# A change to a kernel

A Trainium2 kernel in raw Bass. Each change is traced through the code before it is run; then its result is given, and at the end why.

## The inputs

From the reference program:

~~~python
kernel_name = 'mk_vit_tower_d2_tok_img1024_r4_640e9c'
~~~

The reference program's inputs, by name, type and shape:

~~~text
x: float32 [64, 3, 128, 128]
L0_tok_W1: float32 [768, 256]
L0_tok_b1: float32 [256]
L0_tok_W2: float32 [256, 256]
L0_tok_b2: float32 [256]
L0_attn_Wq: float32 [256, 1024]
L0_attn_Wk: float32 [256, 1024]
L0_attn_Wv: float32 [256, 1024]
L0_attn_Wo: float32 [1024, 256]
L0_ffn_sh_gate: float32 [256, 128]
L0_ffn_sh_up: float32 [256, 128]
L0_ffn_sh_down: float32 [128, 256]
L0_ffn_r_gate: float32 [7, 256, 128]
L0_ffn_r_up: float32 [7, 256, 128]
L0_ffn_r_down: float32 [7, 128, 256]
L0_ffn_w_r: float32 [256, 7]
L0_ffn_b_r: float32 [7]
L0_ffn_routing_bias: float32 [7]
L1_attn_wq: float32 [256, 64]
L1_attn_bq: float32 [64]
L1_attn_wqc: float32 [64, 128]
L1_attn_bqc: float32 [128]
L1_attn_wqr: float32 [256, 128]
L1_attn_bqr: float32 [128]
L1_attn_wkv: float32 [256, 64]
L1_attn_bkv: float32 [64]
L1_attn_wkr: float32 [256, 128]
L1_attn_bkr: float32 [128]
L1_attn_wkc: float32 [64, 128]
L1_attn_bkc: float32 [128]
L1_attn_wv: float32 [64, 256]
L1_attn_bv: float32 [256]
L1_attn_wo: float32 [256, 256]
L1_attn_bo: float32 [256]
L1_ffn_router_weight: float32 [16, 256]
L1_ffn_router_bias: float32 [16]
L1_ffn_w_gate: float32 [16, 128, 256]
L1_ffn_w_up: float32 [16, 128, 256]
L1_ffn_w_down: float32 [16, 256, 128]
~~~

## The kernel

This version passes the check below. Parts that the changes do not touch are left out, as marked.

~~~python
import math
from contextlib import ExitStack
import numpy as np
import concourse.bass as bass
from concourse import mybir
F32 = mybir.dt.float32
F32R = mybir.dt.float32r
BF16 = mybir.dt.bfloat16
ALU = mybir.AluOpType
ACT = mybir.ActivationFunctionType
AX = mybir.AxisListType
P = 128
D = 256
KD = D // P
IMAGES = 64
SEQ = 64
TOKENS = IMAGES * SEQ
TILE = 512
TILES = TOKENS // TILE
BLOCKS = TOKENS // P
CH = TILE // P
IMG_T = TILE // SEQ
PATCH = 3 * 16 * 16
KP = PATCH // P
EPS = 1e-5
NEG = -1e30
HEADS = 16
PAIRS = HEADS // 2
DK0 = 64
DK1 = D // HEADS
QKV0 = HEADS * DK0
HB0 = QKV0 // P
INNER = 128
# ... lines 34 to 39 stand in the diff
CHUNKS0 = ((0, 12), (12, 24), (24, 32))
MOVES0 = (("weights", 0), ("scatter", 0), ("scatter", 1), ("scatter", 2), ("gather", 0), ("gather", 1), ("gather", 2))
OWN_FROM0 = 8
CHUNKS = ((0, 8), (8, 20), (20, 28), (28, 32))
MOVES = (("scatter", 0), ("scatter", 1), ("gather", 0), ("scatter", 2), ("gather", 1), ("scatter", 3), ("gather", 2), ("gather", 3))
E0, E1 = 8, 16
SPLIT_EXPERTS = E0 + E1
GROUPS, GROUP_K = 4, 2
ROW = D + E1
DVE_BN = 6
def is_first(i):
    return isinstance(i, int) and i == 0
def at_least(eng, sem, value):
    if not isinstance(value, int) or value > 0:
        eng.wait_ge(sem, value)
def hold(eng, sem, value):
    eng.wait_ge(sem, value)
    eng.nop(nofuse=True)
def looped(eng, n, body):
    body(0)
    with eng.Fori(1, n - 1) as i:
        body(i)
    body(n - 1, last=True)
def row_statistics(dve, core, st, stats, step, block, count):
    for c in range(count):
        last = dve.bn_stats(st[:, c, :], core.h[:, bass.ds(block + c, 1), :].rearrange("p a n -> p (a n)"))
    last.then_inc(stats, 1)
    hold(dve, stats, 3 * step + 1)
    for c in range(count):
        last = dve.bn_aggr(st[:, c, 0:2], st[:, c, :])
    last.then_inc(stats, 1)
    dve.wait_ge(stats, 3 * step + 2)
    dve.tensor_scalar(core.mv[:, bass.ds(block, count), :], st[:, :, 0:2], 1.0, None, ALU.mult).then_inc(stats, 1)
def product3(eng, out, lhs, rhs, start=True, stop=True, skip=False):
    terms = ((0, 0), (0, 1), (1, 0))
    for n, (a, b) in enumerate(terms):
        mm = eng.matmul(out, lhs[a], rhs[b], start=start and n == 0, stop=stop and n == len(terms) - 1, skip_group_check=skip)
    return mm
def both_values(nc, two, most):
    _, values = nc.values_load_multi_w_load_instructions(two, engines=(mybir.EngineType.PE,), min_val=0, max_val=most)
    return values
class Core:
    def __init__(self, nc, ctx, dram):
        self.nc, self.ctx, self.dram = nc, ctx, dram
        self.early, self.spent = None, []
        sb = self.sb
        self.h = sb(ctx, "h", [P, BLOCKS, D])
        self.mv = sb(ctx, "mv", [P, BLOCKS, 2])
        self.var_eps, self.rstd = sb(ctx, "var_eps", [P, BLOCKS]), sb(ctx, "rstd", [P, BLOCKS])
        self.xn0 = sb(ctx, "xn0", [P, CH, ROW])
        self.ident = sb(ctx, "ident", [P, P])
        self.ident_bf = sb(ctx, "ident_bf", [P, P], BF16)
        self.mask = sb(ctx, "mask", [P, SEQ])
        self.mask_bf = sb(ctx, "mask_bf", [P, TILE], BF16)
        self.steps = sb(ctx, "steps", [P, P])
        self.before_bf = sb(ctx, "before_bf", [P, P], BF16)
        self.ones_bf = sb(ctx, "ones_bf", [P, P], BF16)
        widths = (E0, E1)
        self.wr = [[sb(ctx, f"wr_{part}{i}", [P, KD, n], F32R) for part in ("hi", "lo")] for i, n in enumerate(widths)]
        self.bias = [[sb(ctx, f"router_bias{i}{j}", [P, n]) for j in range(2)] for i, n in enumerate(widths)]
        self.norm = Norm(self)
    def sb(self, ctx, name, shape, dt=F32):
        return ctx.enter_context(self.nc.sbuf_tensor(name, shape, dt))
    def ps(self, ctx, name, shape):
        return ctx.enter_context(self.nc.psum_tensor(name, shape, F32))
    def sem(self, name):
        if self.early is None:
            return self.ctx.enter_context(self.nc.semaphore(name))
        self.spent.append(self.early.enter_context(self.nc.semaphore(name)))
        return self.spent[-1]
    def clear_spent(self, pool):
        numbers = sorted(handle.num for handle in self.spent)
        assert numbers == list(range(numbers[0], numbers[-1] + 1))
        pool.sem_clear(range(numbers[0], numbers[-1] + 1))
def patch_phase(core, stages, w_qk):
    nc, d = core.nc, core.dram
    with ExitStack() as ctx:
        sb = lambda name, shape, dt=F32: core.sb(ctx, "pa_" + name, shape, dt)
        sem = lambda name: core.sem("pa_" + name)
# ... lines 119 to 317 left out
class Pairs:
    def __init__(self, chunks, rooms):
# ... lines 320 to 333 left out
        self.chunk_end = [max(i for i in self.of_move if self.order[i][1] == c) for c in range(len(chunks))]
# ... lines 335 to 338 left out
def shared_phase(core, experts, width, top_k, chunks, moves, combine_step, next_w):
# ... lines 340 to 343 left out
    rooms = [most_blocks(count * P, top_k, real) for count in counts]
    count, room = max(counts), max(rooms)
    plan = Pairs(chunks, rooms)
    total = len(plan.order) + 3
    groups = [(c, first) for c, (low, high) in enumerate(chunks) for first in range(low, high, 2)]
    LOADS, STORES = 4, 2
    with ExitStack() as ctx:
# ... lines 351 to 356 left out
        xt = [[sb(f"xt_{part}{i}", [P, KD * 2 * P], F32R) for i in range(2)] for part in ("hi", "lo")]
        gated = [sb(f"gated{i}", [P, 2, INNER]) for i in range(2)]
        hid = [[sb(f"hid_{part}{i}", [P, 2 * P], F32R) for i in range(2)] for part in ("hi", "lo")]
        y = [sb(f"y{i}", [P, 2, D]) for i in range(STORES)]
        yg = [xn[:, 2 * top_k * i:2 * top_k * (i + 1), :] for i in range(RING)]
        comb_, scores_, vals_, above_, equal_, rank_, sel_, restart_ = (
            sb(n, [P, count, width]) for n in ("comb", "scores", "vals", "above", "equal", "rank", "sel", "restart"))
        restart_e_ = {n: sb(f"restart_e{n}", [P, width, n]) for n in sorted(set(counts))}
        inc_, slot_ = sb("inc", [P, width * count]), rank_[:].rearrange("p b e -> p (b e)")
        sel_bf_ = sb("sel_bf", [P, width * count], BF16)
        top_, tally_ = sb("top", [P, count, 8]), sb("tally", [P, count])
        nblk, cum, base, ones = (sb(n, [P, width]) for n in ("nblk", "cum", "base", "ones"))
        starts = sb("starts", [P, count])
        big = sb("big", [P, max(count * top_k * width, room * width)])
        weight = sb("weight", [P, BLOCKS, top_k])
        row_of = sb("row_of", [P, BLOCKS, top_k], mybir.dt.int32)
        expert_f = sb("expert_f", [1, room])
        expert_at = sb("expert_at", [1, len(chunks), room], mybir.dt.int32)
        st = sb("st", [P, CH, DVE_BN])
        p_xt, p_gu, p_y = ([core.ps(ctx, name + f"p_{n}{i}", [P, TILE]) for i in range(2)] for n in ("xt", "gu", "y"))
        p_ht, p_small = core.ps(ctx, name + "p_ht", [P, TILE]), core.ps(ctx, name + "p_small", [P, TILE])
        p_lg = p_small[:, 0:2 * width]
        p_rank_, p_tot_ = (p_small[:, at:at + width * count] for at in (2 * width, 2 * width + width * count))
        norm = core.norm
        consts, w_first, w_here = sem("consts"), sem("w_first"), sem("w_here")
        xn_done, turned, xt_hi, xt_lo, projected = (sem(n) for n in ("xn_done", "turned", "xt_hi_done", "xt_lo_done", "projected"))
        logits, biased, sig, route, sel_ready, ranked, routed, known = (
            sem(n) for n in ("logits", "biased", "sig", "route", "sel_ready", "ranked", "routed", "known"))
        silu, valued, hid_turned, hid_hi, hid_lo, down, y_out, y_added = (
            sem(n) for n in ("silu", "valued", "hid_turned", "hid_hi_done", "hid_lo_done", "down", "y_out", "y_added"))
        scattered = [sem(f"scattered{c}") for c in range(len(chunks))]
        loaded = [sem(f"loaded{i}") for i in range(LOADS)]
        y_stored = [sem(f"y_stored{i}") for i in range(STORES)]
        gathered = [sem(f"gathered{i}") for i in range(RING)]
        rounds, combined = sem("rounds"), sem("combined")
        next_here, next_split, stats = [sem("next_here0"), sem("next_here1")], sem("next_split"), sem("stats")
        burst, pace, chosen_in = (10, 10, 1), (1, 1, 2), 5
        def own_rows(n):
            return core.xn0[:, n, 0:D] if n < CH else xn[:, n - CH, :]
        def own_block(i):
            _, c, j = plan.order[i]
            return chunks[c][0] + 2 * j
        block = ctx.enter_context(nc.Block())
        @block.sync
        def _(sp):
            for first in range(experts - 1, -1, -1):
                for part in range(2):
                    sp.dma_start(w[part][:, first * WCOLS:(first + 1) * WCOLS].bitcast(F32), d["we_parts"][part, first])\
                        .then_inc(w_first if first == real else w_here, 16)
            def load(x):
                _, c, j = plan.order[plan.of_move[x]]
                if j == 0:
                    sp.wait_ge(scattered[c], 16 * counts[c] * top_k)
                if x >= LOADS:
                    sp.wait_ge(turned, plan.of_move[x - LOADS] + 1)
                sp.dma_start(moved[x % LOADS][:], d["rows0"][c][2 * P * j:2 * P * (j + 1)].rearrange("(b p) n -> p b n", p=P))\
                    .then_inc(loaded[x % LOADS], 16)
            def store(x):
                _, c, j = plan.order[plan.of_move[x]]
                sp.wait_ge(y_out, x + 1)
                sp.dma_start(d["results0"][c][2 * P * j:2 * P * (j + 1)].rearrange("(b p) n -> p b n", p=P), y[x % STORES][:])\
                    .then_inc(y_stored[x % STORES], 16)
            for x in range(-LOADS, len(plan.of_move) + 3):
                if 0 <= x + LOADS < len(plan.of_move):
                    load(x + LOADS)
                if 0 <= x - 3 < len(plan.of_move):
                    store(x - 3)
        @block.gpsimd
        def _(pool):
            pool.memset(restart_[:], 1.0)
            for part in restart_e_.values():
                pool.memset(part[:], 1.0)
            pool.memset(ones[:], 1.0)
            pool.memset(vals_[:], -1.0).then_inc(consts, 1)
            pool.wait_ge(consts, 1)
            pool.memset(restart_[:, :, 0:1], 0.0)
            for part in restart_e_.values():
                last = pool.memset(part[:, :, 0:1], 0.0)
            last.then_inc(consts, 1)
# ... lines 436 to 443 stand in the diff
                                                oob_is_err=False).then_inc(scattered[c], 16)
            def gather(c):
                if c == 0:
                    for sent in range(sum(high <= CH + 2 * top_k * RING or low < CH + 2 * top_k * RING for low, high in chunks)):
                        pool.wait_ge(scattered[sent], 16 * counts[sent] * top_k)
                for i in range(STORES):
                    pool.wait_ge(y_stored[i], 16 * sum(x % STORES == i for x in range(plan.moves_in[c])))
                for g, (of, first) in enumerate(groups):
                    if of != c:
# ... lines 453 to 458 stand in the diff
                                                    in_=d["results0"][c][0:rooms[c] * P],
                                                    in_offset=bass.IndirectOffsetOnAxis(ap=row_of[:, first + n, k:k + 1], axis=0),
                                                    bounds_check=rooms[c] * P - 1, oob_is_err=False).then_inc(gathered[g % RING], 16)
            for move, c in moves:
                if move == "scatter":
                    scatter(c)
                elif move == "gather":
                    gather(c)
                else:
                    split_pieces(pool, *next_w, d["wa1"], 4, next_here, next_split)
        @block.scalar
        def _(act):
            def turned_high(i):
                act.wait_ge(turned, i + 1)
                if i >= 2:
                    act.wait_ge(projected, i - 1)
                act.copy(xt[0][i % 2][:], p_xt[i % 2][:]).then_inc(xt_hi, 1)
            def gate(i):
                h = i
                act.wait_ge(projected, i + 1)
                if h >= 2:
                    act.wait_ge(hid_turned, h - 1)
                act.activation(gated[h % 2][:], p_gu[h % 2][:].rearrange("p (b n) -> p b n", n=2 * INNER)[:, :, 0:INNER], ACT.Silu)\
                   .then_inc(silu, 1)
            def hidden_high(i):
                h = i
                act.wait_ge(hid_turned, h + 1)
                if h >= 2:
                    act.wait_ge(down, h - 1)
                act.copy(hid[0][h % 2][:], p_ht[:, 0:2 * P]).then_inc(hid_hi, 1)
            def result(i):
                h, x = i, plan.moves[i]
                act.wait_ge(down, h + 1)
                if x >= STORES:
                    act.wait_ge(y_stored[x % STORES], 16 * (x // STORES))
                act.copy(y[x % STORES][:].rearrange("p b n -> p (b n)"), p_y[h % 2][:]).then_inc(y_out, 1)
            for s in range(total):
                for i in plan.steps(0, s):
                    turned_high(i)
                for i in plan.steps(1, s):
                    gate(i)
                for i in plan.steps(2, s):
                    hidden_high(i)
                for i in plan.steps(3, s):
                    if not plan.is_own[i]:
                        result(i)
                if s == 2:
                    norm.root(act, norm.LATE)
                for c in range(len(chunks)):
                    if s == plan.last_own[c] + 1:
                        act.wait_ge(biased, c + 1)
                        act.activation(scores_[:, 0:counts[c]], comb_[:, 0:counts[c]], ACT.Sigmoid).then_inc(sig, 1)
            norm.root(act, norm.EARLY)
        @block.vector
        def _(dve):
            then = Chain(dve, route)
            flat = lambda a: a.rearrange("p b e -> p (b e)")
            def normalise_pair(i):
                n = own_block(i)
                for m in (n, n + 1):
                    last = dve.tensor_scalar(own_rows(m), core.h[:, m, :], core.mv[:, m, 0:1], core.rstd[:, m:m + 1],
                                             ALU.subtract, ALU.mult)
                last.then_inc(xn_done, 1)
            def turned_low(i):
                dve.wait_ge(xt_hi, i + 1)
                dve.tensor_tensor(xt[1][i % 2][:], p_xt[i % 2][:], xt[0][i % 2][:].bitcast(F32), ALU.subtract).then_inc(xt_lo, 1)
            def take_logits(i):
                at = 2 * plan.order[i][2]
                dve.wait_ge(projected, i + 1)
                dve.tensor_tensor(comb_[:, at:at + 2, :], p_lg.rearrange("p (b e) -> p b e", e=width),
                                  bias[0][:].rearrange("p (b e) -> p b e", b=1).broadcast_to([P, 2, width]), ALU.add).then_inc(logits, 1)
            def hidden_values(i):
                h = i
                dve.wait_ge(silu, h + 1)
                up = p_gu[h % 2][:].rearrange("p (b n) -> p b n", n=2 * INNER)[:, :, INNER:2 * INNER]
                dve.tensor_tensor(gated[h % 2][:], gated[h % 2][:], up, ALU.mult).then_inc(valued, 1)
            def hidden_low(i):
                h = i
# ... lines 537 to 547 left out
            def routing(c):
# ... lines 549 to 551 left out
                wide, choices = [P, count, width], [P, count, top_k, width]
                top, tally = top_[:, 0:count], tally_[:, 0:count]
                inc, slot, p_rank, p_tot = (of_expert(part, c) for part in (inc_, slot_, p_rank_, p_tot_))
                of_block = lambda a: a.rearrange("p (b e) -> p b e", e=1).broadcast_to(wide)
                def maxima(of, start, end):
                    for n in range(start, end):
                        last = dve.max(top[:, n, :], of[:, n, :])
                    then(last)
                dve.wait_ge(logits, plan.owns[plan.last_own[c]] + 1)
                dve.tensor_tensor(comb, comb, bias[1][:].rearrange("p (c n) -> p c n", c=1).broadcast_to(wide), ALU.add).then_inc(biased, 1)
                yield
                dve.wait_ge(sig, c + 1)
                then(dve.tensor_copy(vals[:, :, 0:real], scores[:, :, 0:real]))
                maxima(vals, 0, count // 2)
                yield
                maxima(vals, count // 2, count)
                kth = top[:, :, top_k - 1:top_k].broadcast_to(wide)
                dve.tensor_tensor(above, vals, kth, ALU.is_gt)
                then(dve.tensor_tensor(equal, vals, kth, ALU.is_equal))
                yield
                then(dve.tensor_reduce(tally, above, AX.X, ALU.add))
                then(dve.tensor_tensor_scan(flat(rank), flat(restart), flat(equal), 0.0, ALU.mult, ALU.add))
                then(dve.tensor_tensor(rank, rank, of_block(tally), ALU.add))
                yield
                then(dve.tensor_scalar(rank, rank, float(top_k), None, ALU.is_le))
                then(dve.tensor_tensor(equal, equal, rank, ALU.mult))
                then(dve.tensor_tensor(sel, equal, above, ALU.add))
                dve.tensor_copy(of_expert(sel_bf_, c), sel.rearrange("p b e -> p e b")).then_inc(sel_ready, 1)
                yield
                dve.wait_ge(ranked, c + 1)
                then(dve.tensor_tensor_scan(flat(inc), flat(restart_e), flat(p_tot), 0.0, ALU.mult, ALU.add))
                each = starts[:, 0:count].rearrange("p (e b) -> p e b", e=1).broadcast_to([P, width, count])
                then(dve.tensor_tensor(slot, inc[:, :, count - 1:count].broadcast_to([P, width, count]), each, ALU.is_gt))
                then(dve.tensor_reduce(nblk[:], slot, AX.X, ALU.add))
                yield
                then(dve.tensor_tensor(inc, inc, p_tot, ALU.subtract))
                then(dve.tensor_tensor_scan(cum[:], ones[:], nblk[:], 0.0, ALU.mult, ALU.add))
                then(dve.tensor_tensor(base[:], cum[:], nblk[:], ALU.subtract))
                bases = base[:].rearrange("p (e b) -> p e b", b=1).broadcast_to([P, width, count])
                then(dve.scalar_tensor_tensor(inc, bases, float(P), inc, ALU.mult, ALU.add))
                yield
                then(dve.tensor_tensor(slot, inc, p_rank, ALU.add))
                then(dve.scalar_tensor_tensor(placed, slot.rearrange("p e b -> p b e"), 1.0, sel, ALU.add, ALU.mult))
                maxima(placed, 0, count // 2)
                yield
                maxima(placed, count // 2, count)
                dve.tensor_scalar(row_of[:, low:high, :], top[:, :, 0:top_k], -1.0, None, ALU.add).then_inc(routed, 1)
                yield
                reached = big[0:1, 0:rooms[c] * width].rearrange("p (j e) -> p j e", e=width)
                ends = cum[0:1, :].rearrange("p (j e) -> p j e", j=1).broadcast_to([1, rooms[c], width])
                here = core.steps[0:1, 0:rooms[c]].rearrange("p (j e) -> p j e", e=1).broadcast_to([1, rooms[c], width])
                then(dve.tensor_tensor(reached, ends, here, ALU.is_le))
                then(dve.tensor_reduce(expert_f[:, 0:rooms[c]], reached, AX.X, ALU.add))
                dve.tensor_scalar(expert_at[:, c, 0:rooms[c]], expert_f[:, 0:rooms[c]], float(real - 1), float(WCOLS), ALU.min, ALU.mult)\
                   .then_inc(known, 1)
                yield
                then(dve.tensor_tensor(comb, sel, scores, ALU.mult))
                then(dve.tensor_reduce(tally, comb, AX.X, ALU.add))
                then(dve.reciprocal(tally, tally))
                then(dve.tensor_tensor(comb, comb, of_block(tally), ALU.mult))
                yield
                which = big[:, 0:count * top_k * width].rearrange("p (b k e) -> p b k e", k=top_k, e=width)
                per_choice = lambda a: a.rearrange("p b (k e) -> p b k e", k=1).broadcast_to(choices)
                mine = top[:, :, 0:top_k].rearrange("p b (k e) -> p b k e", e=1).broadcast_to(choices)
                then(dve.tensor_tensor(which, per_choice(placed), mine, ALU.is_equal))
                yield
                then(dve.tensor_tensor(which, which, per_choice(comb), ALU.mult))
                then(dve.tensor_reduce(weight[:, low:high, :], which, AX.X, ALU.add))
            def combine(g):
                c, first = groups[g]
                dve.wait_ge(gathered[g % RING], 16 * 2 * top_k * (g // RING + 1))
                for k in range(top_k):
                    if k > 0:
                        dve.wait_ge(rounds, g * (top_k - 1) + k)
                    for n in range(2):
                        row = core.h[:, first + n, :]
                        last = dve.scalar_tensor_tensor(row, yg[g % RING][:, n * top_k + k, :], weight[:, first + n, k:k + 1], row,
                                                        ALU.mult, ALU.add)
                    last.then_inc(combined if k == top_k - 1 else rounds, 1)
# ... lines 631 to 639 stand in the diff
                    dve.wait_ge(stats, 3 * (TILES - 2))
                    norm.request(dve, norm.EARLY)
            dve.tensor_scalar(starts[:], core.steps[:, 0:count], float(P), None, ALU.mult)
            dve.wait_ge(consts, 2)
            pending = None
            for s in range(total):
                for i in plan.steps(-2, s):
                    if plan.is_own[i] and plan.owns[i] >= CH // 2:
                        normalise_pair(i)
                for i in plan.steps(0, s):
                    turned_low(i)
                for i in plan.steps(1, s):
                    if plan.is_own[i]:
                        if pending is not None and plan.order[i][2] == 0:
                            for _ in pending:
                                pass
                        take_logits(i)
                    hidden_values(i)
                for i in plan.steps(2, s):
                    hidden_low(i)
                for i in plan.steps(3, s):
                    if plan.is_own[i]:
                        add_shared(i)
                if s == 1:
                    norm.last_tiles(dve, st, count=1)
                if s == 3:
                    norm.invert(dve, norm.LATE)
                for c in range(len(chunks)):
                    if s > plan.last_own[c] + 1 and (c + 1 == len(chunks) or s <= plan.last_own[c + 1] + 1):
                        for _ in range(pace[c]):
                            next(pending, None)
                for c in range(len(chunks)):
                    if s == plan.last_own[c] + 1:
                        pending = routing(c)
                        for _ in range(burst[c]):
                            next(pending, None)
                for g in combined_at.get(s, []):
                    finish(g)
            for at in sorted(combined_at):
                for g in combined_at[at]:
                    if at >= total:
                        finish(g)
            norm.first_rows(dve)
        @block.tensor
        def _(pe):
            columns = {}
            def find_experts(i):
                _, c, j = plan.order[i]
                if j == 0:
                    pe.wait_ge(known, c + 1)
                columns[i, 0], columns[i, 1] = both_values(nc, expert_at[0:1, c, 2 * j:2 * j + 2], (experts - 1) * WCOLS)
            def turn_pair(i):
                if plan.is_own[i]:
                    if plan.owns[i] >= CH // 2:
                        pe.wait_ge(xn_done, plan.owns[i] - CH // 2 + 1)
                    rows = [own_rows(own_block(i) + b) for b in range(2)]
                else:
                    x = plan.moves[i]
                    pe.wait_ge(loaded[x % LOADS], 16 * (x // LOADS + 1))
                    rows = [moved[x % LOADS][:, b, :] for b in range(2)]
                if i >= 2:
                    pe.wait_ge(xt_lo, i - 1)
                for k in range(KD):
                    for b in range(2):
                        last = pe.transpose(p_xt[i % 2][:, (2 * k + b) * P:(2 * k + b + 1) * P], rows[b][:, k * P:(k + 1) * P], core.ident[:])
                last.then_inc(turned, 1)
            def project(i):
                pe.wait_ge(xt_lo, i + 1)
                of_block = lambda k, b: [part[i % 2][:, (2 * k + b) * P:(2 * k + b + 1) * P] for part in xt]
                if plan.is_own[i]:
                    o = plan.owns[i]
                    if o >= 1:
                        pe.wait_ge(logits, o)
                    if plan.order[i][1] > 0:
                        pe.wait_ge(routed, plan.order[i][1])
                    for b in range(2):
                        for k in range(KD):
                            last = product3(pe, p_lg[:, b * width:(b + 1) * width], of_block(k, b), [part[:, k, :] for part in wr],
# ... lines 718 to 773 left out
class Flow:
    def __init__(self, chunks, rooms, members):
# ... lines 776 to 793 left out
        self.chunk_end = [self.last_unit[max(i for i in self.of_move if self.order[i][1] == c)] for c in range(len(chunks))]
# ... lines 795 to 801 left out
def grouped_phase(core, experts, top_k, chunks, moves, out):
# ... lines 803 to 810 left out
    groups = [(c, first) for c, (low, high) in enumerate(chunks) for first in range(low, high, 2)]
    LOADS, STORES = 4, 2
    with ExitStack() as ctx:
# ... lines 814 to 823 left out
        yg = [xn[:, 2 * GROUP_K * i:2 * GROUP_K * (i + 1), 0:D].rearrange("p (k n) d -> p k n d", k=GROUP_K) for i in range(RING)]
# ... lines 825 to 851 left out
        scattered = [sem(f"scattered{c}") for c in range(len(chunks))]
        loaded = [sem(f"loaded{i}") for i in range(LOADS)]
        y_stored = [sem(f"y_stored{i}") for i in range(STORES)]
        gathered = [sem(f"gathered{i}") for i in range(RING)]
# ... lines 856 to 862 left out
        for g, (c, first) in enumerate(groups):
            combine_at[g] = flow.chunk_end[c] + 7 + math.ceil(4.6 * ((first - chunks[c][0]) // 2 + 1))
        block = ctx.enter_context(nc.Block())
        @block.sync
        def _(sp):
            for first in range(0, experts, 4):
                for part in range(2):
                    sp.dma_start(w[part][:, first * WCOLS:(first + 4) * WCOLS].bitcast(F32).rearrange("p (a n) -> p a n", n=WCOLS),
                                 d["we_parts"][part, E0 + first:E0 + first + 4].rearrange("a p n -> p a n")).then_inc(w_here, 16)
            def load(x):
                _, c, j = flow.order[flow.of_move[x]]
                if j == 0:
                    sp.wait_ge(scattered[c], 16 * counts[c] * GROUP_K)
# ... lines 876 to 885 left out
            def store_out(g):
                first = groups[g][1]
                sp.wait_ge(combined, g + 1)
                sp.dma_start(out[:, first:first + 2, :], core.h[:, first:first + 2, :]).then_inc(stored, 16)
            sent = 0
            for x in range(-LOADS, len(flow.of_move)):
                if x + LOADS < len(flow.of_move):
                    load(x + LOADS)
                if x >= 0:
                    store(x)
                    while sent < len(groups) and combine_at[sent] < flow.last_unit[flow.of_move[x]]:
                        store_out(sent)
                        sent += 1
            for g in range(sent, len(groups)):
# ... lines 900 to 902 left out
        def _(pool):
# ... lines 904 to 915 left out
            def scatter(c):
                pool.wait_ge(routed, c + 1)
                sent = 0
                for n in range(*chunks[c]):
                    for k in range(GROUP_K):
                        if c > 0 and sent > 0:
                            pool.wait_ge(scattered[c], 16 * sent)
                        sent += 1
                        pool.indirect_dma_start(out=d["rows"][c][0:rooms[c] * P],
                                                out_offset=bass.IndirectOffsetOnAxis(ap=row_of[:, n, k:k + 1], axis=0),
                                                in_=own_rows(n), in_offset=None, bounds_check=rooms[c] * P - 1,
                                                oob_is_err=False).then_inc(scattered[c], 16)
            def gather(c):
                if c == 0:
                    for sent in range(sum(low < CH + 2 * GROUP_K * RING for low, _ in chunks)):
                        pool.wait_ge(scattered[sent], 16 * counts[sent] * GROUP_K)
                for i in range(STORES):
                    pool.wait_ge(y_stored[i], 16 * sum(x % STORES == i for x in range(flow.moves_in[c])))
                for g, (of, first) in enumerate(groups):
                    if of != c:
                        continue
                    if g >= RING:
                        pool.wait_ge(combined, g - RING + 1)
                    got = 2 * GROUP_K * (g // RING)
                    for n in range(2):
                        for k in range(GROUP_K):
                            if c < len(chunks) - 1:
                                if n + k > 0:
                                    pool.wait_ge(gathered[g % RING], 16 * (got + GROUP_K * n + k))
                                elif first > chunks[c][0]:
                                    pool.wait_ge(gathered[(g - 1) % RING], 16 * 2 * GROUP_K * ((g - 1) // RING + 1))
                            pool.indirect_dma_start(out=yg[g % RING][:, k, n, :], out_offset=None,
                                                    in_=d["results"][c][0:rooms[c] * P],
                                                    in_offset=bass.IndirectOffsetOnAxis(ap=row_of[:, first + n, k:k + 1], axis=0),
                                                    bounds_check=rooms[c] * P - 1, oob_is_err=False).then_inc(gathered[g % RING], 16)
# ... lines 951 to 999 left out
        def _(dve):
# ... lines 1001 to 1041 left out
            def routing(c):
# ... lines 1043 to 1087 left out
                kth = top[:, :, top_k - 1:top_k].broadcast_to(wide)
# ... lines 1089 to 1095 left out
                then(dve.tensor_scalar(rank, rank, float(top_k), None, ALU.is_le))
# ... lines 1097 to 1138 left out
            def combine(g):
                _, first = groups[g]
                rows = core.h[:, first:first + 2, :]
                dve.wait_ge(gathered[g % RING], 16 * 2 * GROUP_K * (g // RING + 1))
                dve.tensor_tensor(rows, rows, yg[g % RING][:, 0], ALU.add).then_inc(halfway, 1)
                dve.wait_ge(halfway, g + 1)
                dve.tensor_tensor(rows, rows, yg[g % RING][:, 1], ALU.add).then_inc(combined, 1)
# ... lines 1146 to 1314 left out
def attention0_phase(core, w_in, w_qk):
    nc, d = core.nc, core.dram
    nb = HB0
    with ExitStack() as ctx:
# ... lines 1319 to 1336 left out
        blank = [(rows, first, min(first + 8, rows.shape[0] // P)) for rows in d["rows0"] + d["rows"] for first in range(0, rows.shape[0] // P, 8)]
# ... lines 1338 to 1356 left out
        def _(sp):
            sp.wait_ge(e_free, 1)
            for e in range(SPLIT_EXPERTS):
# ... lines 1360 to 1365 left out
                for rows, first, end in blank[e * len(blank) // SPLIT_EXPERTS:(e + 1) * len(blank) // SPLIT_EXPERTS]:
                    width = rows.shape[1]
                    sp.dma_start(rows[first * P:end * P].rearrange("(b p) n -> p b n", p=P),
                                 zero[:, 0:width].rearrange("p (b n) -> p b n", b=1).broadcast_to([P, end - first, width])).then_inc(filled, 16)
# ... lines 1370 to 1372 left out
        def _(pool):
# ... lines 1374 to 1385 left out
            first = core.h[:, 0:CH, :]
            pool.tensor_tensor(first, first, core.xn0[:, :, 0:D], ALU.add).then_inc(residual, 1)
# ... lines 1388 to 1984 left out
            def pair(t2, last=False):
                for u in range(2):
                    t = 2 * t2 + u
                    g, n = CH * t, t + 1
                    more = not (last and u == 1)
                    turn_probabilities(g, 0)
                    if not is_first(t):
                        output(g - 1)
                    scores(t, u, g + 2, 2)
                    if more:
                        from_rows(n, 1)
                    values(t, u, g, 0)
                    if more:
                        from_rows(n, 2)
                        from_rows(n, 3)
                    turn_probabilities(g + 1, 1)
                    output(g)
                    if more:
                        from_rows(n, 4)
                        from_compressed(n)
                    scores(t, u, g + 3, 3)
                    values(t, u, g + 1, 1)
                    turn_probabilities(g + 2, 2)
                    output(g + 1)
                    if more:
                        scores(n, 1 - u, g + 4, 0)
                        values_in(n)
                    values(t, u, g + 2, 2)
                    if not last:
                        turn_rows(n + 1)
                    turn_probabilities(g + 3, 3)
                    if more:
                        scores(n, 1 - u, g + 5, 1)
                    output(g + 2)
                    values(t, u, g + 3, 3)
                    if not last:
                        from_rows(n + 1, 0)
            turn_rows(0)
            for i in range(5):
                from_rows(0, i)
            from_compressed(0)
            values_in(0)
            scores(0, 0, 0, 0)
            turn_rows(1)
            scores(0, 0, 1, 1)
            from_rows(1, 0)
            looped(pe, TILES // 2, pair)
            output(CH * TILES - 1)
def rows_to_blocks(w):
    return w.reshape(w.shape[0] // P, P, w.shape[1]).transpose(1, 0, 2)
def pack_attention0(wq, wk, wv, wo):
    qk = np.stack([rows_to_blocks(w).reshape(P, KD, HB0, P) for w in (wq, wk)], axis=1)
    parts = [qk.transpose(0, 3, 1, 2, 4).reshape(P, -1), rows_to_blocks(wv).reshape(P, -1), rows_to_blocks(wo).reshape(P, -1)]
    flat = np.concatenate(parts, axis=1)
    return np.ascontiguousarray(flat.reshape(P, 8, 1024).transpose(1, 0, 2))
def swap_halves(w):
    half = w.shape[-1] // 2
    return np.concatenate([w[..., half:], w[..., :half]], axis=-1)
def rope_tables():
    inv = (1.0 / np.float32(10000.0) ** (np.arange(0, P, 2, dtype=np.float32) / np.float32(P))).astype(np.float32)
    freqs = np.arange(SEQ, dtype=np.float32)[:, None] * inv[None, :]
    emb = np.concatenate([freqs, freqs], axis=-1).T
    sign = np.where(np.arange(P) < P // 2, np.float32(-1), np.float32(1))[:, None]
    return np.ascontiguousarray(np.cos(emb)), np.ascontiguousarray(np.sin(emb) * sign)
def pack_attention1(w):
    comp = np.concatenate([w["wq"], w["wkv"]], axis=1)
    from_x = [comp, w["wqr"], swap_halves(w["wqr"]), w["wkr"], swap_halves(w["wkr"])]
    none = np.zeros_like
    parts = [rows_to_blocks(m).reshape(P, -1) for m in from_x]
    parts += [np.concatenate([w["wqc"], none(w["wqc"])]), np.concatenate([none(w["wkc"]), w["wkc"]]),
              np.concatenate([none(w["wv"]), w["wv"]]), rows_to_blocks(w["wo"]).reshape(P, -1)]
    flat = np.concatenate(parts, axis=1)
    flat = np.concatenate([flat, np.zeros((P, 4096 - flat.shape[1]), np.float32)], axis=1)
    bv = w["bv"].reshape(KD, P)
    bias = np.stack([np.concatenate([w["bq"], w["bkv"]]), w["bqr"], swap_halves(w["bqr"]), w["bkr"], swap_halves(w["bkr"]),
                     w["bqc"], w["bkc"], bv[0], bv[1]], axis=1)
    cos, sin = rope_tables()
    odd = (np.arange(P) // DK1) % 2
    return dict(wa1=np.ascontiguousarray(flat.reshape(P, 4, 1024).transpose(1, 0, 2)), bias1=np.ascontiguousarray(bias),
# ... lines 2064 to 2070 stand in the diff
        core = Core(nc, ctx, dram)
        def attention_weights(sub, name):
            return ([core.sb(sub, f"{name}_in{i}", [P, PIECE]) for i in range(2)],
                    [core.sb(sub, f"{name}_{part}", [P, 4 * PIECE], F32R) for part in ("hi", "lo")])
        with ExitStack() as sub:
            w_in, w_qk = attention_weights(sub, "w_qk")
            core.early = ctx.enter_context(ExitStack())
            patch_phase(core, w_in, w_qk)
            attention0_phase(core, w_in, w_qk)
            early, core.early = core.early, None
        with ExitStack() as sub:
            w_in, w = attention_weights(sub, "w_attention1")
            shared_phase(core, E0, 8, 2, CHUNKS0, MOVES0, combine0, (w_in, w))
            attention1_phase(core, w)
        early.close()
        grouped_phase(core, E1, 4, CHUNKS, MOVES, out)
def kernel(**inputs):
    from concourse import bacc
    from concourse.bass_utils import run_bass_kernel_spmd
    a = {k: np.asarray(v) for k, v in inputs.items()}
    arrays = {}
    x = a["x"].reshape(IMAGES, 3, 8, 16, 8, 16).transpose(1, 3, 5, 0, 2, 4).reshape(KP, P, TILES, TILE)
    arrays["x"] = x.transpose(2, 1, 0, 3)
    arrays["W1"], arrays["W2"] = rows_to_blocks(a["L0_tok_W1"]), rows_to_blocks(a["L0_tok_W2"])
    arrays["b1"], arrays["b2"] = a["L0_tok_b1"].reshape(KD, P).T, a["L0_tok_b2"]
    arrays["wa0"] = pack_attention0(*(a[f"L0_attn_W{n}"] for n in "qkvo"))
    arrays.update(pack_attention1({n: a[f"L1_attn_{n}"] for n in (
        "wq", "wqc", "wqr", "wkv", "wkr", "wkc", "wv", "wo", "bq", "bqc", "bqr", "bkv", "bkr", "bkc", "bv", "bo")}))
    arrays["bo"] = a["L1_attn_bo"]
    def pack_routed(gate, up, down):
        wide = np.concatenate([gate.reshape(-1, KD, P, INNER), up.reshape(-1, KD, P, INNER)], axis=3)
        return np.concatenate([wide.transpose(0, 2, 1, 3).reshape(-1, P, AT_DOWN), down], axis=2)
    layer0 = pack_routed(*(np.concatenate([a[f"L0_ffn_r_{n}"], a[f"L0_ffn_sh_{n}"][None]]) for n in ("gate", "up", "down")))
    layer1 = pack_routed(*(a[f"L1_ffn_w_{n}"].transpose(0, 2, 1) for n in ("gate", "up", "down")))
    arrays["we"] = np.concatenate([layer0, layer1])
    pad = lambda m: np.concatenate([m, np.zeros(m.shape[:-1] + (1,), m.dtype)], axis=-1)
    arrays["wr0"] = rows_to_blocks(pad(a["L0_ffn_w_r"]))
    arrays["rb0"] = np.stack([pad(a["L0_ffn_b_r"]), pad(a["L0_ffn_routing_bias"])])
    arrays["wr1"] = rows_to_blocks(a["L1_ffn_router_weight"].T)
    arrays["rb1"] = np.stack([np.zeros(E1, np.float32), a["L1_ffn_router_bias"]])
    arrays["ident"] = np.eye(P, dtype=np.float32)
    arrays["steps"] = np.arange(P, dtype=np.float32)
    arrays["earlier"] = np.triu(np.ones((P, P), np.float32), 1)
    at = np.arange(SEQ)
    arrays["mask"] = np.tile(np.where(at[None, :] > at[:, None], np.float32(NEG), np.float32(0)), (2, 1))
    nc = bacc.Bacc("TRN2", target_bir_lowering=False, num_devices=1)
    arrays = {f"in_{k}": np.ascontiguousarray(v, dtype=np.float32) for k, v in arrays.items()}
    dram = {k[3:]: nc.dram_tensor(k, v.shape, F32, kind="ExternalInput").ap() for k, v in arrays.items()}
    dram["we_parts"] = nc.dram_tensor("we_parts", (2, SPLIT_EXPERTS, P, WCOLS), F32).ap()
    rooms = [most_blocks((high - low) * P, 2, E0 - 1) * P for low, high in CHUNKS0]
    dram["rows0"] = [nc.dram_tensor(f"rows0_{c}", (rows, D), F32).ap() for c, rows in enumerate(rooms)]
    dram["results0"] = [nc.dram_tensor(f"results0_{c}", (rows, D), F32).ap() for c, rows in enumerate(rooms)]
    rooms = [most_blocks((high - low) * P, GROUP_K, GROUPS) * P for low, high in CHUNKS]
    dram["rows"] = [nc.dram_tensor(f"rows{c}", (rows, ROW), F32).ap() for c, rows in enumerate(rooms)]
    dram["results"] = [nc.dram_tensor(f"results{c}", (rows, D), F32).ap() for c, rows in enumerate(rooms)]
    out = nc.dram_tensor("out_h", (TOKENS, D), F32, kind="ExternalOutput").ap()
    build(nc, dram, out.rearrange("(b p) n -> p b n", p=P))
    r = run_bass_kernel_spmd(nc, [arrays], core_ids=[0])
    return r.results[0]["out_h"].reshape(IMAGES, SEQ, D)
~~~

## The check

Each version is built for the chip and then run in the instruction-level simulator with its race detector on. The run must end, and the outputs must be finite and agree with the reference within bounds. A version can fail by a data race, a semaphore race, a deadlock, NaN or inf, wrong values, a read of memory that it has not written, or a refusal by the build. The simulator fills memory that was never written with NaN and refuses most reads of bytes that still belong to an earlier tile.

## Change 1, to the kernel above

~~~diff
--- before.py
+++ after.py
@@ -34,6 +34,7 @@
 WCOLS = 2 * D + D
 AT_DOWN = 2 * D
 RING = 3
+PACE = 4
 def most_blocks(tokens, top_k, experts):
     full = (tokens * top_k - experts) // P + experts
     return full + full % 2
@@ -436,8 +437,12 @@
             core.clear_spent(pool)
             def scatter(c):
                 pool.wait_ge(routed, c + 1)
+                sent = 0
                 for n in range(*chunks[c]):
                     for k in range(top_k):
+                        if c > 0 and sent > 0 and sent % PACE == 0:
+                            pool.wait_ge(scattered[c], 16 * sent)
+                        sent += 1
                         pool.indirect_dma_start(out=d["rows0"][c][0:rooms[c] * P],
                                                 out_offset=bass.IndirectOffsetOnAxis(ap=row_of[:, n, k:k + 1], axis=0),
                                                 in_=own_rows(n), in_offset=None, bounds_check=rooms[c] * P - 1,
@@ -453,6 +458,8 @@
                         continue
                     if g >= RING:
                         pool.wait_ge(combined, g - RING + 1)
+                    if c < len(chunks) - 1 and first > chunks[c][0]:
+                        pool.wait_ge(gathered[(g - 1) % RING], 16 * 2 * top_k * ((g - 1) // RING + 1))
                     for n in range(2):
                         for k in range(top_k):
                             pool.indirect_dma_start(out=yg[g % RING][:, n * top_k + k, :], out_offset=None,
@@ -631,9 +638,10 @@
                 if (first + 2) % CH == 0 and first + 2 <= norm.SPLIT:
                     hold(dve, combined, g + 1)
                     row_statistics(dve, core, st, stats, first // CH, first + 2 - CH, CH)
-            combined_at = {}
+            combined_at, latest = {}, 0
             for g, (c, first) in enumerate(groups):
-                combined_at.setdefault(plan.chunk_end[c] + combine_step(c, (first - chunks[c][0]) // 2), []).append(g)
+                latest = max(latest, plan.chunk_end[c] + combine_step(c, (first - chunks[c][0]) // 2))
+                combined_at.setdefault(latest, []).append(g)
             def finish(g):
                 combine(g)
                 if groups[g][1] + 2 == norm.SPLIT:
@@ -2064,7 +2072,7 @@
                 bo=w["bo"].reshape(1, D), cos=cos, sin=sin,
                 head_mask=np.stack([1 - odd, odd], axis=1).astype(np.float32))
 def combine0(c, entry):
-    wait, apart = ((9, 1.9), (6, 1.9), (99, 1))[c]
+    wait, apart = ((11, 2.4), (7, 2.4), (99, 1))[c]
     return wait + math.ceil(apart * (entry + 1))
 def build(nc, dram, out):
     with ExitStack() as ctx:
~~~

### Trace

1. The diff, in order.
 - `PACE = 4` is a new module constant.
 - `scatter(c)` of `shared_phase` gets a counter `sent` and a Pool wait on `scattered[c]`.
 - `gather(c)` gets a Pool wait on `gathered[(g - 1) % RING]`.
 - `combined_at` keys now go through a running maximum `latest`. This touches DVE program order, `combined`, `rounds`, `stats`, `core.h` and the `yg` slots.
 - `combine0` changes from (9, 1.9), (6, 1.9) to (11, 2.4), (7, 2.4). The last chunk keeps (99, 1).
 No buffer, bank, shape or operand changes.

2. The scatter pacing. CHUNKS0 gives 12, 12 and 8 blocks, so with `top_k` 2 there are 24, 24 and 16 scatters. For c=0 the condition `c > 0` is false and nothing is added. For c=1:
 - sent=0..3: four DMAs are issued.
 - sent=4: `pool.wait_ge(scattered[1], 64)`. Exactly four DMAs were issued, each with +16, so 64 needs all four complete.
 - sent=12: wait 192 after twelve DMAs.
 - sent=20: wait 320 after twenty, then four more up to 384.
 For c=2 the waits are 64, 128 and 192, and the end is 256.
 Could partial increments of a later DMA meet a wait? The Trainium skill on DMA warns that two DMAs in flight on one semaphore can fill each other's count. Here the threshold always equals the sum of everything issued, so no later DMA can contribute. The sync engine still waits `16 * counts[c] * top_k` = 384 or 256, again the whole sum. Closed.

3. Can the pacing wait stick? Each DMA it covers was already issued on the same queue, with `pool.wait_ge(routed, c + 1)` and any earlier pacing wait behind it. A DMA completes without any engine, so the wait is met. The name `sent` is local to `scatter`. The `for sent in range(...)` of `gather` is another function's local, so neither disturbs the other.

4. The gather wait. There are 6, 6 and 4 groups, g=0..15, with 2*top_k = 4 DMAs each, +64 per group on slot g%3.
 - g=0: first equals `chunks[0][0]`, so no wait.
 - g=1: waits `gathered[0]` ≥ 64*(0//3+1) = 64, filled by group 0.
 - g=3: waits `combined` ≥ 1, then `gathered[2]` ≥ 64 from group 2.
 - g=5: waits `gathered[1]` ≥ 64*(4//3+1) = 128, groups 1 and 4.
 - g=6: the first of chunk 1, no wait of this kind.
 - g=11: waits `gathered[1]` ≥ 64*(10//3+1) = 256, groups 1, 4, 7, 10.
 - g=12..15: c equals len(chunks)-1, so none.
 In every case the threshold is the total issued on that slot so far, because the next user of slot (g-1)%3 is group g+2, later in Pool order. It is unambiguous and depends only on issued DMAs. No cycle is possible through it, since it needs nothing from DVE.

5. Does the slot reuse still hold? `yg[g % RING]` is rewritten by group g only after `pool.wait_ge(combined, g - RING + 1)`. That count proves combine(g-3) finished only if combines run in increasing g. For g=3 the wait is 1, which must be combine(0). So the order of `combined_at` matters and is examined next.

6. Order of combines. Chunk 0 offsets from `chunk_end[0]` are 11+ceil(2.4*(e+1)) for e=0..5: 14, 16, 19, 21, 23, 26. Chunk 1 offsets from `chunk_end[1]` are 10, 12, 15, 17, 19, 22. Without a maximum, group 6 would come before group 5 if `chunk_end[1]` were less than 16 steps after `chunk_end[0]`. The new `latest = max(latest, ...)` makes the keys non-decreasing in g. Equal keys append in g order, and `finish` walks the list. The loop runs s ascending, and the tail loop uses `sorted(combined_at)` with `at >= total`. So the order is 0..15 everywhere. The chain `rounds` ≥ g+1 and `hold(dve, combined, g + 1)` counts correctly. The suspicion that the new spacing disorders combines closes on the `max` line.

7. Is any group dropped or run twice? `most_blocks(1536, 2, 7)` is 23+7=30, so 15 pairs; `most_blocks(1024, 2, 7)` is 15+7=22, so 11 pairs. With 16 own pairs, 15+15+11+16 = 57 entries and `total` = 60. Keys below 60 run in the loop, the others in the tail. Chunk 2's are at least 99 plus, so all go to the tail. No key falls between the two ranges.

8. Deadlock through DVE. Pool's order is scatter 0, 1, 2, then gather 0, so combine(0) blocks DVE until scatter(2) has passed `routed` ≥ 3, which DVE's own routing(2) must increment first. The exact `last_own` line is left out, but every key moves later: chunk 0 from 11 to 14 at least, chunk 1 from 8 to 10, and a maximum only raises it. Everything that combine(g) needs from DVE's earlier steps, such as `routed`, `xt_lo`, `valued`, was available at the former smaller step and is also available at the later one.

9. The reverse: does anything earlier in DVE or another engine wait for a combine that now comes later? `combined` is waited on by Pool in gather and by the `hold`. `rounds` is waited on only by DVE itself. Pool has no scatter left after gather 0, so delaying it holds back no `load`. ACT's `result` waits `y_stored`, raised by SP, whose `store` and `load` wait `y_out`, `scattered` and `turned`, none fed by a combine. ACT's `norm.root(act, norm.EARLY)` comes after its loop and can wait for the request. No printed wait inside the pipeline steps depends on combines.

10. Stores behind gather. For gather(0), `y_stored` needs SP to store chunk 0's last move x, which follows load(x+7), which waits `turned` of move x+3. That sits a few order entries after `chunk_end[0]`, and DVE now goes at least 14 steps beyond before blocking. The margin grows. For chunk 1 it grows from 8 to at least 10.

11. Data hazards of a later combine on `core.h`. `add_shared` writes the rows of own pairs at stage 3, before combines as before; its lines are left out. `weight` and `row_of` are indexed by block, `low:high`, so routing(c+1) does not overwrite them. `st` is shared between `norm.last_tiles` at s == 1 and `row_statistics`, whose first use is after combine(1) at offset 16, still later. Within `row_statistics` the steps run 0..5 in g order, so `stats` thresholds 3*step+1 and 3*step+2 match, provided the unprinted `last_tiles` counts as before.

12. `yg` overlaying `xn`: rows 0..11 are own blocks 4..15. Gather 0 still waits `scattered[0]` ≥ 384 and `scattered[1]` ≥ 384, since lows 0 and 12 are below 16. The pacing leaves those totals intact. The guard stands.

13. Weighing. The added waits are on exact totals of already issued DMAs. Delayed combines keep their order through `latest`, and no printed pipeline wait is fed by them. The riskiest access is the DMA write into `yg[g % RING]` for g ≥ 3 under the new schedule, closed by `pool.wait_ge(combined, g - RING + 1)` with monotone keys. The remaining doubt is in unprinted norm and `add_shared` lines. The forecast is that the version passes.

Verdict before the run: it passes the check (chance of passing: 94 in 100).

### Result

The version passed the check. It also gave the right result on a Trainium2 chip.

## Why change 1 passed

A near version deadlocked:

~~~text
DeadlockException: Deadlock detected!
simulate(): machine quiescent with 14 timeline(s) still parked — deadlock:
  Core 0: DVE waits for an instruction of its own.
  The program has branches, so an instruction said to be still to come may never run.
  Core 0: DVE is stuck at I-5832 (TensorScalarPtr, kernel.py:635): e0_rounds (Sem200) is 6 and must be >= 7. DVE I-5842 (TensorScalarPtr, kernel.py:635) would add 1, but comes 6 instructions after this wait, on the same engine; 9 more instructions would add to it.
  Core 0: SP is stuck at I-3966 (DMACopy, kernel.py:41
~~~

From that version to this one:

~~~diff
--- before.py
+++ after.py
@@ -639,7 +639,8 @@
                     hold(dve, combined, g + 1)
                     row_statistics(dve, core, st, stats, first // CH, first + 2 - CH, CH)
-            combined_at = {}
+            combined_at, latest = {}, 0
             for g, (c, first) in enumerate(groups):
-                combined_at.setdefault(plan.chunk_end[c] + combine_step(c, (first - chunks[c][0]) // 2), []).append(g)
+                latest = max(latest, plan.chunk_end[c] + combine_step(c, (first - chunks[c][0]) // 2))
+                combined_at.setdefault(latest, []).append(g)
             def finish(g):
                 combine(g)
~~~

The place most easily broken is the order in which DVE runs `combine(g)`. Inside it, `dve.wait_ge(rounds, g * (top_k - 1) + k)` is a wait for g + 1, so it assumes that all lower groups have already added to `rounds`.

With `wait, apart` at 11 and 2.4, group 5 gets `chunk_end[0]` + 26. Group 6 gets `chunk_end[1]` + 7 + 3, so it comes first when the two ends lie less than 16 steps apart. The old constants gave 21 and 8, a limit of 13, which the starting kernel met.

The near version shows the inversion. After groups 0 to 4, `rounds` is 5. Group 6 adds one, giving 6, and waits for 7. The missing increment is group 5's, later on DVE itself: the message reads "is 6 and must be >= 7", with I-5842 six instructions later. The nine further increments are those of groups 7 to 15.

`latest = max(latest, ...)` makes the keys non-decreasing in g, and equal keys are appended in g order, so every threshold is met by earlier instructions. The same order also keeps `pool.wait_ge(combined, g - RING + 1)` a proof that the slot's own combine has finished.

The deciding rule comes from the code, and the message confirms it.

The trace in hindsight. The forecast was right. Step 6 decided it: it gave the condition for the inversion, ends less than 16 steps apart, and closed it on the `max` line. Step 5 tied the same order to the reuse of `yg`. One clause of step 8 is too wide: "every key moves later" does not hold for chunk 2, which keeps (99, 1), as step 1 says; its unchanged keys lie in the tail, so the verdict does not rest on it. The recounted offsets (14 to 26, 10 to 22), gather thresholds (64, 128, 256) and scatter totals (384, 384, 256) hold. Steps 8, 10 and 11 rested on left-out lines of `Pairs`, `norm` and `add_shared`. The 57 entries of step 7 did too. The pass settles their doubts for the simulator, and the right result on the chip agrees for that run.

To carry over. When a change respaces work placed by computed step numbers, compare the last key of one chunk with the first key of the next. A wait whose threshold is an ordinal such as g + 1, fed by the same engine, needs the items to run in that ordinal order.
